# Start-up and layer-change reordering across the engines: first two slots, weight splits and second-layer weight loads

A Trainium2 kernel in raw Bass, reviewed for correctness before it was run.

## The reference

~~~python
import numpy as np
import jax
import jax.numpy as jnp
def _softmax(x, axis=-1):
    return jax.nn.softmax(x, axis=axis)
def _gelu(x):
    return jax.nn.gelu(x, approximate=True)
def _silu(x):
    return jax.nn.silu(x)
def _sigmoid(x):
    return jax.nn.sigmoid(x)
def _layernorm(x, axis=-1, eps=1e-05):
    m = jnp.mean(x, axis=axis, keepdims=True)
    v = jnp.var(x, axis=axis, keepdims=True)
    return (x - m) / jnp.sqrt(v + eps)
def _scatter_add(tgt, idx, src, axis=0):
    return tgt.at[idx].add(src)
def _segment_sum(src, seg, n):
    return jax.ops.segment_sum(src, seg, n)
kernel_name = 'mk_cond_seq_d2_seqx_r2_cb07d2'
def setup_inputs(seed: int=0):
    np.random.seed(seed)
    _w = jnp.asarray
    def _rec_inputs():
        import jax
        import jax.numpy as jnp
        _rk = jax.random.key(seed)
        x = -0.0003929 + 0.9999 * jax.random.normal(jax.random.fold_in(_rk, 1), (32, 128, 512), jnp.float32)
        _lenS = 128 - jax.random.randint(jax.random.fold_in(_rk, 7), (32,), 0, max(1, 128 // 4) + 1, jnp.int32)
        _lenS2 = 128 - jax.random.randint(jax.random.fold_in(_rk, 8), (32,), 0, max(1, 128 // 4) + 1, jnp.int32)
        cond_2048 = 0.00782532 + 1.00527 * jax.random.normal(jax.random.fold_in(_rk, 11), (32, 1024), jnp.float32)
        _validS = jnp.arange(128)[None, :] < _lenS[:, None]
        _validS2 = jnp.arange(128)[None, :] < _lenS2[:, None]
        _causal = jnp.tril(jnp.ones((128, 128), dtype=bool))
        mask_BxS_ik0 = jnp.where(jnp.broadcast_to(_validS[:, :], (32, 128)), 0, 1).astype(jnp.int32)
        mask_BxSx1_fk1 = jnp.where(jnp.ones((32, 128, 1), dtype=bool), 1.0, 0.0).astype(jnp.float32)
        return (x, cond_2048, mask_BxS_ik0, mask_BxSx1_fk1)
    x, cond_2048, mask_BxS_ik0, mask_BxSx1_fk1 = _rec_inputs()
    def _L0_cond_setup():
        import jax, jax.numpy as jnp
        import numpy as np
        H = 16
        LN_EPS = 1e-05
        def _layernorm(x, scale, bias):
            mu = jnp.mean(x, axis=-1, keepdims=True)
            var = jnp.var(x, axis=-1, keepdims=True)
            return (x - mu) * jax.lax.rsqrt(var + LN_EPS) * scale + bias
        key = jax.random.key(seed)
        ks = jax.random.split(key, 8)
        B, T, D, E = (4, 2048, 512, 1024)
        s = 0.02
        return {'x': jax.random.normal(ks[0], (B, T, D), jnp.float32), 'emb': jax.random.normal(ks[1], (B, E), jnp.float32), 'src_mask': jax.random.randint(ks[2], (B, T), 0, 2).astype(jnp.int32), 'norm_scale': jnp.ones((D,), jnp.float32), 'norm_bias': jnp.zeros((D,), jnp.float32), 'Wq': jax.random.normal(ks[3], (D, D), jnp.float32) * s, 'bq': jnp.zeros((D,), jnp.float32), 'Wk': jax.random.normal(ks[4], (D, D), jnp.float32) * s, 'bk': jnp.zeros((D,), jnp.float32), 'Wv': jax.random.normal(ks[5], (D, D), jnp.float32) * s, 'bv': jnp.zeros((D,), jnp.float32), 'film_emb_W': jax.random.normal(ks[6], (E, 2 * D), jnp.float32) * s, 'film_emb_b': jnp.zeros((2 * D,), jnp.float32), 'film_norm_scale': jnp.ones((D,), jnp.float32), 'film_norm_bias': jnp.zeros((D,), jnp.float32), 'film_out_W': jax.random.normal(ks[7], (D, D), jnp.float32) * s, 'film_out_b': jnp.zeros((D,), jnp.float32)}
    _L0_cond_all = _L0_cond_setup()
    _L0_cond_in = {k: v for k, v in _L0_cond_all.items() if k in ('norm_scale', 'norm_bias', 'Wq', 'bq', 'Wk', 'bk', 'Wv', 'bv', 'film_emb_W', 'film_emb_b', 'film_norm_scale', 'film_norm_bias', 'film_out_W', 'film_out_b')}
    del _L0_cond_all
    def _L1_cond_setup():
        import jax, jax.numpy as jnp
        import numpy as np
        B, T, D, H, TE = (4, 1024, 512, 8, 1024)
        EPS = 1e-05
        def _ln(x, w, b):
            m = jnp.mean(x, axis=-1, keepdims=True)
            v = jnp.mean((x - m) ** 2, axis=-1, keepdims=True)
            return (x - m) * jax.lax.rsqrt(v + EPS) * w + b
        key = jax.random.key(seed)
        ks = jax.random.split(key, 16)
        s = 0.02
        inp = {'x': jax.random.normal(ks[0], (B, T, D), jnp.float32), 'emb': jax.random.normal(ks[1], (B, TE), jnp.float32), 'src_mask': (jax.random.uniform(ks[2], (B, T, 1)) > 0.2).astype(jnp.float32), 'num_head': H, 'ln_w': jnp.ones((D,), jnp.float32), 'ln_b': jnp.zeros((D,), jnp.float32), 'Wq': jax.random.normal(ks[3], (D, D), jnp.float32) * s, 'bq': jnp.zeros((D,), jnp.float32), 'Wk': jax.random.normal(ks[4], (D, D), jnp.float32) * s, 'bk': jnp.zeros((D,), jnp.float32), 'Wv': jax.random.normal(ks[5], (D, D), jnp.float32) * s, 'bv': jnp.zeros((D,), jnp.float32), 'W_emb': jax.random.normal(ks[6], (TE, 2 * D), jnp.float32) * s, 'b_emb': jnp.zeros((2 * D,), jnp.float32), 'ln2_w': jnp.ones((D,), jnp.float32), 'ln2_b': jnp.zeros((D,), jnp.float32), 'W_out': jax.random.normal(ks[7], (D, D), jnp.float32) * s, 'b_out': jnp.zeros((D,), jnp.float32)}
        return inp
    _L1_cond_all = _L1_cond_setup()
    _L1_cond_in = {k: v for k, v in _L1_cond_all.items() if k in ('ln_w', 'ln_b', 'Wq', 'bq', 'Wk', 'bk', 'Wv', 'bv', 'W_emb', 'b_emb', 'ln2_w', 'ln2_b', 'W_out', 'b_out')}
    del _L1_cond_all
    return {'x': x, 'cond_2048': cond_2048, 'mask_BxS_ik0': mask_BxS_ik0, 'mask_BxSx1_fk1': mask_BxSx1_fk1, 'L0_cond_norm_scale': _L0_cond_in['norm_scale'], 'L0_cond_norm_bias': _L0_cond_in['norm_bias'], 'L0_cond_Wq': _L0_cond_in['Wq'], 'L0_cond_bq': _L0_cond_in['bq'], 'L0_cond_Wk': _L0_cond_in['Wk'], 'L0_cond_bk': _L0_cond_in['bk'], 'L0_cond_Wv': _L0_cond_in['Wv'], 'L0_cond_bv': _L0_cond_in['bv'], 'L0_cond_film_emb_W': _L0_cond_in['film_emb_W'], 'L0_cond_film_emb_b': _L0_cond_in['film_emb_b'], 'L0_cond_film_norm_scale': _L0_cond_in['film_norm_scale'], 'L0_cond_film_norm_bias': _L0_cond_in['film_norm_bias'], 'L0_cond_film_out_W': _L0_cond_in['film_out_W'], 'L0_cond_film_out_b': _L0_cond_in['film_out_b'], 'L1_cond_ln_w': _L1_cond_in['ln_w'], 'L1_cond_ln_b': _L1_cond_in['ln_b'], 'L1_cond_Wq': _L1_cond_in['Wq'], 'L1_cond_bq': _L1_cond_in['bq'], 'L1_cond_Wk': _L1_cond_in['Wk'], 'L1_cond_bk': _L1_cond_in['bk'], 'L1_cond_Wv': _L1_cond_in['Wv'], 'L1_cond_bv': _L1_cond_in['bv'], 'L1_cond_W_emb': _L1_cond_in['W_emb'], 'L1_cond_b_emb': _L1_cond_in['b_emb'], 'L1_cond_ln2_w': _L1_cond_in['ln2_w'], 'L1_cond_ln2_b': _L1_cond_in['ln2_b'], 'L1_cond_W_out': _L1_cond_in['W_out'], 'L1_cond_b_out': _L1_cond_in['b_out']}
def reference(x, cond_2048, mask_BxS_ik0, mask_BxSx1_fk1, L0_cond_norm_scale, L0_cond_norm_bias, L0_cond_Wq, L0_cond_bq, L0_cond_Wk, L0_cond_bk, L0_cond_Wv, L0_cond_bv, L0_cond_film_emb_W, L0_cond_film_emb_b, L0_cond_film_norm_scale, L0_cond_film_norm_bias, L0_cond_film_out_W, L0_cond_film_out_b, L1_cond_ln_w, L1_cond_ln_b, L1_cond_Wq, L1_cond_bq, L1_cond_Wk, L1_cond_bk, L1_cond_Wv, L1_cond_bv, L1_cond_W_emb, L1_cond_b_emb, L1_cond_ln2_w, L1_cond_ln2_b, L1_cond_W_out, L1_cond_b_out):
    import jax
    import jax.numpy as jnp
    def _L0_cond_ref(x, emb, src_mask, norm_scale, norm_bias, Wq, bq, Wk, bk, Wv, bv, film_emb_W, film_emb_b, film_norm_scale, film_norm_bias, film_out_W, film_out_b):
        import jax, jax.numpy as jnp
        import numpy as np
        H = 16
        LN_EPS = 1e-05
        def _layernorm(x, scale, bias):
            mu = jnp.mean(x, axis=-1, keepdims=True)
            var = jnp.var(x, axis=-1, keepdims=True)
            return (x - mu) * jax.lax.rsqrt(var + LN_EPS) * scale + bias
        B, T, D = x.shape
        dh = D // H
        xn = _layernorm(x, norm_scale, norm_bias)
        q = xn @ Wq + bq
        k = xn @ Wk + bk
        v = xn @ Wv + bv
        mask = (src_mask == 1)[:, :, None]
        k = jnp.where(mask, -jnp.inf, k)
        v = jnp.where(mask, 0.0, v)
        q = q.reshape(B, T, H, dh).transpose(0, 2, 1, 3)
        k = k.reshape(B, T, H, dh).transpose(0, 2, 1, 3)
        v = v.reshape(B, T, H, dh).transpose(0, 2, 1, 3)
        q = jax.nn.softmax(q, axis=-1)
        k = jax.nn.softmax(k, axis=2)
        attn = jnp.einsum('bhse,bhsd->bhed', k, v)
        y = jnp.einsum('bhtd,bhed->bhte', q, attn)
        y = y.transpose(0, 2, 1, 3).reshape(B, T, D)
        emb_out = jax.nn.silu(emb) @ film_emb_W + film_emb_b
        scale, shift = jnp.split(emb_out, 2, axis=-1)
        h = _layernorm(y, film_norm_scale, film_norm_bias) * (1.0 + scale[:, None, :]) + shift[:, None, :]
        h = jax.nn.silu(h) @ film_out_W + film_out_b
        return x + h
    def _L1_cond_ref(x, emb, src_mask, num_head, ln_w, ln_b, Wq, bq, Wk, bk, Wv, bv, W_emb, b_emb, ln2_w, ln2_b, W_out, b_out):
        import jax, jax.numpy as jnp
        import numpy as np
        B, T, D, H, TE = (4, 1024, 512, 8, 1024)
        EPS = 1e-05
        def _ln(x, w, b):
            m = jnp.mean(x, axis=-1, keepdims=True)
            v = jnp.mean((x - m) ** 2, axis=-1, keepdims=True)
            return (x - m) * jax.lax.rsqrt(v + EPS) * w + b
        b, t, d = x.shape
        h = num_head
        dh = d // h
        xn = _ln(x, ln_w, ln_b)
        q = xn @ Wq + bq
        k = xn @ Wk + bk + (1.0 - src_mask) * -1000000.0
        q = jax.nn.softmax(q.reshape(b, t, h, dh), axis=-1)
        k = jax.nn.softmax(k.reshape(b, t, h, dh), axis=1)
        v = ((xn @ Wv + bv) * src_mask).reshape(b, t, h, dh)
        att = jnp.einsum('bnhd,bnhl->bhdl', k, v)
        y = jnp.einsum('bnhd,bhdl->bnhl', q, att).reshape(b, t, d)
        emb_out = (jax.nn.silu(emb) @ W_emb + b_emb)[:, None, :]
        scale, shift = jnp.split(emb_out, 2, axis=2)
        hh = _ln(y, ln2_w, ln2_b) * (1.0 + scale) + shift
        hh = jax.nn.silu(hh) @ W_out + b_out
        return x + hh
    x = _L0_cond_ref(x, cond_2048, mask_BxS_ik0, L0_cond_norm_scale, L0_cond_norm_bias, L0_cond_Wq, L0_cond_bq, L0_cond_Wk, L0_cond_bk, L0_cond_Wv, L0_cond_bv, L0_cond_film_emb_W, L0_cond_film_emb_b, L0_cond_film_norm_scale, L0_cond_film_norm_bias, L0_cond_film_out_W, L0_cond_film_out_b)
    x = _L1_cond_ref(x, cond_2048, mask_BxSx1_fk1, 8, L1_cond_ln_w, L1_cond_ln_b, L1_cond_Wq, L1_cond_bq, L1_cond_Wk, L1_cond_bk, L1_cond_Wv, L1_cond_bv, L1_cond_W_emb, L1_cond_b_emb, L1_cond_ln2_w, L1_cond_ln2_b, L1_cond_W_out, L1_cond_b_out)
    return x
_drawn_inputs = setup_inputs
def setup_inputs(seed=0):
    import zlib
    import numpy as np
    out = dict(_drawn_inputs(seed))
    spreads = {'L0_cond_norm_scale': (1.0, 0.2),
     'L0_cond_norm_bias': (0.0, 0.1),
     'L0_cond_bq': (0.0, 0.285),
     'L0_cond_bk': (0.0, 0.8),
     'L0_cond_bv': (0.0, 0.1),
     'L0_cond_film_emb_b': (0.0, 0.1),
     'L0_cond_film_norm_scale': (1.0, 0.2),
     'L0_cond_film_norm_bias': (0.0, 0.289),
     'L0_cond_film_out_b': (0.0, 0.1),
     'L1_cond_ln_w': (1.0, 0.2),
     'L1_cond_ln_b': (0.0, 0.273),
     'L1_cond_bq': (0.0, 0.8),
     'L1_cond_bk': (0.0, 0.1),
     'L1_cond_bv': (0.0, 0.1),
     'L1_cond_b_emb': (0.0, 0.1),
     'L1_cond_ln2_w': (1.0, 0.2),
     'L1_cond_ln2_b': (0.0, 0.285),
     'L1_cond_b_out': (0.0, 0.1)}
    factors = {'L1_cond_Wq': 8.0}
    for name, (base, spread) in spreads.items():
        noise = np.random.default_rng([zlib.crc32(name.encode()), seed]).standard_normal(out[name].shape)
        drawn = base * np.exp(spread * noise) if base else spread * noise
        out[name] = jnp.asarray(drawn.astype(out[name].dtype))
    for name, factor in factors.items():
        out[name] = (out[name] * factor).astype(out[name].dtype)
    return out
~~~

## The kernel before

This version passed the check below.

Parts that the change does not touch are left out, as marked.

~~~python
from contextlib import ExitStack
import concourse.bass as bass
from concourse import mybir
F32 = mybir.dt.float32
F32R = mybir.dt.float32r
I32 = mybir.dt.int32
ALU = mybir.AluOpType
ACT = mybir.ActivationFunctionType
AX = mybir.AxisListType
P = 128
VECTORS = ["norm_scale", "norm_bias", "bk", "film_scale", "film_bias", "film_b"]
MATS = ["k", "v", "q", "o"]
EPS = 1e-5
BIG = 2.0 ** 127
HUGE = 3.0e38
def build_blocks(nc, x, cond, mask0, mask1, weights, film_w, vec_rows, bias_rows, out):
    B, T, D = x.shape
    E = cond.shape[1]
    C = D // P
    EC = E // P
    NT = 2 * B
    PAIR = 2 * T
    Q = P // 32
    HEAD = [D // 16, D // 8]
    NSTEP = NT
    VROWS = vec_rows.shape[0] // 2
# ... lines 27 to 33 left out
    with ctx:
        def sb(name, shape, dt=F32):
            return ctx.enter_context(nc.sbuf_tensor(name, shape, dt))
        def sem(name):
            return ctx.enter_context(nc.semaphore(name))
        X = sb("X", [P, B, D])
        WH = [sb(f"WH_{m}", [P, C, D], F32R) for m in MATS]
        WL = [sb(f"WL_{m}", [P, C, D], F32R) for m in MATS]
        STAGE = sb("STAGE", [P, C, D])
        XN = sb("XN", [P, 2, D])
        XS = sb("XS", [P, Q, 2, C, 32])
        XT = sb("XT", [P, Q, 2, C, 32])
        XF = [sb(f"XF{n}", [P, 2, PAIR]) for n in range(2)]
        XH = [sb(f"XH{n}", [P, C, PAIR], F32R) for n in range(2)]
        XL = [sb(f"XL{n}", [P, C, PAIR], F32R) for n in range(2)]
        SK = sb("SK", [P, 2, 4, T])
        KT = sb("KT", [P, Q, 2, 4, 32])
        EK = sb("EK", [P, Q, 2, 2, 2, 32])
        SQ = [sb(f"SQ{n}", [P, D]) for n in range(2)]
        VV = sb("VV", [P, 3, D])
        EQ = sb("EQ", [P, D])
        ATT = sb("ATT", [P, 2, 2 * (P + Q)])
        YN = sb("YN", [P, D])
        Z = sb("Z", [P, D])
        H = sb("H", [P, D])
        HH = sb("HH", [P, D], F32R)
        HL = sb("HL", [P, D], F32R)
        BB = sb("BB", [P, 3, D])
        MB = [sb(f"MB{n}", [P, PAIR]) for n in range(2)]
        ident = sb("ident", [P, P])
        VALID = [sb(f"VALID{l}", [P, B]) for l in range(2)]
        CT = sb("CT", [P, EC, B])
        G = sb("G", [P, C, B])
        U = sb("U", [P, C, B])
        FA = [sb(f"FA{l}", [P, C, B]) for l in range(2)]
        FC = [sb(f"FC{l}", [P, C, B]) for l in range(2)]
        VC = sb("VC", [P, 2 * VROWS])
        CP = sb("CP", [P, D])
        FOLD = sb("FOLD", [P, B])
        half = sb("half", [P, 1])
        RING = 8
        BNX, BNY = sb("BNX", [P, 6]), sb("BNY", [P, 6])
        MVX = sb("MVX", [P, RING, 2])
        RSX = sb("RSX", [P, RING])
        VEX = sb("VEX", [P, 1])
        NBX = sb("NBX", [P, RING])
        MVY = sb("MVY", [P, 2])
        RSY = sb("RSY", [P, 1])
        VEY = sb("VEY", [P, 1])
        KM = sb("KM", [P, 2, 2])
        KB = sb("KB", [P, 2, 2])
        KN = sb("KN", [P, 2, 2])
        SE = sb("SE", [P, 4])
        RE = sb("RE", [P, 4])
        NBY = sb("NBY", [P, 1])
        QM = sb("QM", [P, D // min(HEAD)])
        RQ = sb("RQ", [P, 16])
        XD = nc.dram_tensor("x_turned", [2, P, Q, 2 * C * 32], F32, kind="Internal").ap()
        KD = nc.dram_tensor("k_turned", [2, P, Q, 2 * C * 32], F32, kind="Internal").ap()
        ones = EK[:, 0, :, :, :, :].rearrange("p a t c n -> p (a t c n)")[:, 0:P]
        VR = H[0:2 * VROWS, 0:P]
        COND = KT[0:B, :, :, :, :].rearrange("b q h a n -> b (q h a n)")
        CTH = [Z[0:B, :], EQ[0:B, :]]
        MI = SQ[1][0:B, 0:T].bitcast(I32)
        MF = SQ[1][0:B, T:2 * T]
        MT = SQ[1][0:B, 2 * T:3 * T]
        STAGES = [STAGE, X[:, 8:12, :], X[:, 12:16, :]] + [STAGE] * 5
        FQ = 2 * D // 4
        FILM0 = X[:, 16:32, :].rearrange("p (k h) n -> p k (h n)", h=2)
        FILM1 = STAGE[:, :, :].rearrange("p c (h n) -> p (c h) n", h=2)
        PS = ctx.enter_context(nc.psum_tensor("PS", [P, 8, 512], F32))
        B_K, B_VO, B_Q, B_XK, B_TQ, B_TY, B_Y = 0, 1, 2, 3, 4, 5, 6
        B_ATT = B_XK
        B_X = [B_XK, B_Y]
        XLOADS = [(0, 1), (1, 1), (2, 2), (4, 4), (8, 4), (12, 4)] + [(n, 2) for n in range(16, B, 2)]
# ... lines 109 to 137 left out
        dve_yr, dve_ystat, act_yn = sem("dve_yr"), sem("dve_ystat"), sem("act_yn")
        dve_mask_rows, dve_valid = sem("dve_mask_rows"), sem("dve_valid")
        dve_h, dve_hl, dve_film, dve_own = sem("dve_h"), sem("dve_hl"), sem("dve_film"), sem("dve_own")
        def vec(l, name, c0=0, n=C):
            r = l * VROWS + row_of[name] + c0
            return VC[:, r:r + n]
        def x_load_of(tile):
            return next(n for n, (a, k) in enumerate(XLOADS) if a <= tile < a + k)
        FILM_STEPS = [(0, 0, D), (0, D, D)] + [(1, n * FQ, FQ) for n in range(4)]
        FILM_SLOTS = [1, 2, 6, 9, 12, 15]
        FIRST = 2
        def placed(g):
            return 16 * Q * (g // 2 + 1)
        def placed_x(g):
            return 16 * Q * ((g - FIRST) // 2 + 1)
        def wait_x_low(eng, m):
            if m > 0:
                eng.wait_ge(dve_xl, min(m, 2 * FIRST))
            if m > 2 * FIRST:
                eng.wait_ge(pool_xl, m - 2 * FIRST)
        def stats_at(s):
            return [4, 5] if s == 0 else [s + 5] if s + 5 < NT else []
        def norm_at(s):
            return stats_at(s)
        def keys_at(s):
            return [NT - 1] if s == NT - 2 else []
        def block_turn_at(s):
            g = (s + 3) // 2
            return [g] if s % 2 == 1 and FIRST <= g < NT // 2 else []
        LOW_ON_DVE = [range(C), range(C), [1, 2, 3], [], range(2), range(3), range(2), []]
        SPLIT_FIRST, SPLIT_LAST, SPLIT_END = {B: [5]}, {B - 1: [4], B: [6]}, {1: [3], 34: [7]}
        LAST_USE = {4: pe_k, 5: pe_v, 6: pe_q, 7: pe_o}
        SLOTS = range(NT)
        t0, t1, t2 = NT - 3, NT - 2, NT - 1
        DRAIN = [("add_x", t0 - 1), ("queries", t2), ("norm_y", t0), ("turn", t1), ("attention", t1), ("heads", t1),
                 ("turn_y", t0), ("turn", t2), ("film", t0), ("mix", t1), ("y", t1), ("attention", t2), ("heads", t2),
                 ("h", t0), ("norm_y", t1), ("mix", t2), ("turn_y", t1), ("film", t1), ("h_low", t0), ("output", t0),
                 ("y", t2), ("h", t1), ("norm_y", t2), ("turn_y", t2), ("film", t2), ("h_low", t1), ("output", t1),
                 ("add_x", t0), ("h", t2), ("add_x", t1), ("h_low", t2), ("output", t2), ("add_x", t2)]
        def bank_out(o):
            return {t1: B_K, t2: B_Q}.get(o, B_VO)
        def wait_weights(eng, w, c):
            if w >= 4:
                eng.wait_ge(ld_wc[w - 4][c], 16)
            elif c == 0:
                eng.wait_ge(ld_w[w], 16)
        def low_on_pool(w):
            return [c for c in range(C) if c not in LOW_ON_DVE[w]]
        def split_low(eng, w, chunks):
            for c in chunks:
                wait_weights(eng, w, c)
                eng.wait_ge(act_w, C * w + c + 1)
                eng.tensor_tensor(WL[w % 4][:, c, :], STAGES[w][:, c, :], WH[w % 4][:, c, :].bitcast(F32),
                                  ALU.subtract).then_inc(low_w[w][c], 1)
        def load_mask(eng, g):
            l, r = divmod(g, B // 2)
            src = (mask0, mask1)[l].rearrange("(g t) n -> g (t n)", t=2)[r:r + 1]
            dst = MB[g % 2][:, :].bitcast(I32) if l == 0 else MB[g % 2][:, :]
            eng.dma_start(dst, src.partition_broadcast(P)).then_inc(ld_mb[g % 2], 16)
        block = ctx.enter_context(nc.Block())
        @block.sync
        def _(eng):
            def load_x(n):
                a, k = XLOADS[n]
                eng.dma_start(X[:, a:a + k, :], x[a:a + k].rearrange("b t d -> t b d")).then_inc(ld_x[n], 16)
            def load_w(w):
                src = weights[w // 4][w % 4].rearrange("(c p) n -> p c n", p=P)
                if w < 4:
                    eng.dma_start(STAGES[w][:, :, :], src).then_inc(ld_w[w], 16)
                else:
                    for c in range(C):
                        if w > 4:
                            eng.wait_ge(low_w[w - 1][c], 1)
                        eng.dma_start(STAGE[:, c, :], src[:, c, :]).then_inc(ld_wc[w - 4][c], 16)
            def load_film(n):
                l, a, k = FILM_STEPS[n]
                dst = FILM0[:, :, a:a + k] if l == 0 else FILM1
                eng.dma_start(dst, film_w[l].rearrange("(k p) n -> p k n", p=P)[:, :, a:a + k]).then_inc(ld_film[n], 16)
            def wait_split(w):
                for c in range(C):
                    eng.wait_ge(low_w[w][c], 1)
            def load_second_bias(r, used):
                eng.wait_ge(used, B)
                eng.dma_start(BB[:, r, :], bias_rows[3 + r:4 + r].partition_broadcast(P)).then_inc(ld_bias[3 + r], 16)
            def place_x(g):
                n = g - FIRST
                eng.wait_ge(dve_xs, n + 1)
                eng.dma_start(XD[g % 2], XS[:, :, :, :, :].rearrange("p q t c n -> p q (t c n)")).then_inc(st_xd[g % 2], 16)
                eng.wait_ge(st_xd[g % 2], 16 * (n // 2 + 1))
                eng.wait_ge(act_xf, 2 * g)
                src = XD[g % 2].rearrange("(q f) a r -> a f q r", q=Q)
                for fq in range(Q):
                    eng.dma_start(XT[32 * fq:32 * fq + 32, :, :, :, :].rearrange("p q t c n -> p q (t c n)"), src[fq])\
                       .then_inc(ld_xt[g % 2], 16)
            def place_keys(g):
# ... lines 233 to 235 left out
                if g > 0:
                    eng.wait_ge(pe_att, 2 * g)
                src = KD[g % 2].rearrange("(f t) a r -> a t f r", f=Q)
                for tq in range(Q):
                    eng.dma_start(EK[32 * tq:32 * tq + 32, :, :, :, :, :].rearrange("p f h t c n -> p f (h t c n)"), src[tq])\
                       .then_inc(ld_ek[g % 2], 16)
            def store(b):
                eng.wait_ge(dve_x, B + b + 1)
                eng.dma_start(out[b], X[:, b, :]).then_inc(st_out, 16)
            load_x(0)
            load_x(1)
            load_w(0)
            load_w(1)
            load_w(2)
            load_x(2)
            for r in range(3):
                eng.dma_start(BB[:, r, :], bias_rows[r:r + 1].partition_broadcast(P)).then_inc(ld_bias[r], 16)
            load_film(0)
            load_x(3)
            load_film(1)
            wait_split(0)
            load_w(3)
            wait_split(1)
            load_x(4)
            wait_split(2)
            load_x(5)
            for s in range(1, NT):
                if s >= B + 4:
                    store(s - B - 4)
                if s % 2 == 0 and s + 2 < NT:
                    eng.wait_ge(dve_ka, s)
                    load_mask(eng, s // 2 + 1)
                for g in block_turn_at(s):
                    place_x(g)
                if s == B - 1:
                    load_w(5)
                    load_second_bias(0, dve_v)
                if s == B:
                    load_second_bias(2, pool_bo)
                    load_w(6)
                    load_second_bias(1, dve_q)
                if s == B + 1:
                    load_w(7)
                if s % 2 == 1 and s < NT - 2:
                    place_keys(s // 2)
                if s == NT - 2:
                    place_keys(NT // 2 - 1)
                if s == 3:
                    eng.wait_ge(pe_film, 2)
                    wait_split(3)
                if 3 <= s < 11:
                    load_x(s + 3)
                for n in range(2, 6):
                    if s == FILM_SLOTS[n - 1] + 1:
                        eng.wait_ge(pe_film, n)
                        load_film(n)
                if s == FILM_SLOTS[-1] + 1:
                    eng.wait_ge(pe_film, 6)
                    load_w(4)
            for b in range(B - 4, B):
                store(b)
            eng.wait_ge(st_out, 16 * B)
        @block.gpsimd
        def _(eng):
            eng.memset(ident[:, :], 0.0).then_inc(pool_own, 1)
            eng.wait_ge(pool_own, 1)
            eng.affine_select(out=ident[:, :], in_=ident[:, :], compare_op=ALU.not_equal, fill=1.0,
                              base=0, pattern=[[-1, P]], channel_multiplier=1).then_inc(pool_const, 1)
            eng.memset(half[:, :], -0.5).then_inc(pool_const, 1)
            eng.memset(ones, 1.0).then_inc(pool_const, 1)
            eng.memset(ATT[:, :, :], 0.0).then_inc(pool_const, 1)
            eng.wait_ge(pool_const, 2)
            own = [1]
            def root(var, plus, out_):
                eng.tensor_scalar(plus, var, EPS, None, ALU.add).then_inc(pool_own, 1)
                own[0] += 1
                eng.wait_ge(pool_own, own[0])
                return eng.tensor_tensor(out_, plus, half[:, :], ALU.pow)
            def root_x(n):
                eng.wait_ge(dve_stat, n + 1)
                r = n % RING
                if n - RING >= 2 * FIRST:
                    eng.wait_ge(act_xn, n - RING - 2 * FIRST + 1)
                if n < 2 * FIRST:
                    root(MVX[:, r, 1:2], VEX[:, :], RSX[:, r:r + 1]).then_inc(pool_x, 1)
                else:
# ... lines 322 to 335 left out
            def add_bo(i):
# ... lines 337 to 339 left out
                else:
                    eng.wait_ge(act_xn, i - 2 * FIRST + 1)
                if b == 0:
                    eng.wait_ge(ld_bias[3 * l + 2], 16)
                eng.tensor_tensor(X[:, b, :], X[:, b, :], BB[:, 2, :], ALU.add).then_inc(pool_bo, 1)
            def queries(i):
                w = HEAD[i // B]
# ... lines 347 to 393 left out
        def _(eng):
            eng.dma_start(VR, vec_rows).then_inc(ld_vec, 16)
            load_mask(eng, 0)
            eng.dma_start(COND, cond).then_inc(ld_cond, 16)
            eng.dma_start(MI, mask0).then_inc(ld_mask, 16)
            eng.dma_start(MF, mask1).then_inc(ld_mask, 16)
            load_mask(eng, 1)
            def split_high(w, chunks=range(C)):
                if w in LAST_USE:
                    eng.wait_ge(LAST_USE[w], B)
                for c in chunks:
                    wait_weights(eng, w, c)
                    eng.activation(WH[w % 4][:, c, :], STAGES[w][:, c, :], ACT.Copy).then_inc(act_w, 1)
            def exp_k(i):
                eng.wait_ge(dve_ka, i + 1)
                p = i % 2
# ... lines 410 to 418 left out
            def exp_q(j):
                eng.wait_ge(pe_tq, j + 1)
                eng.wait_ge(pe_y, j)
                eng.activation(EQ[:, :], PS[:, B_TQ, :], ACT.Exp).then_inc(act_eq, 1)
            def film(o):
                l, b = divmod(o, B)
                eng.wait_ge(pe_ty, o + 1)
                eng.wait_ge(dve_film, 2 if l == 0 else 6)
                eng.wait_ge(dve_h, o)
                for c in range(C):
# ... lines 429 to 433 left out
                eng.activation(H[:, :], Z[:, :], ACT.Tanh).then_inc(act_t, 1)
            def values(i):
                l, b = divmod(i, B)
                eng.wait_ge(dve_v, i + 1)
                eng.wait_ge(dve_mask, 1)
                v = VV[:, i % 3, :]
                eng.activation(v, v, ACT.Copy, scale=VALID[l][:, b:b + 1]).then_inc(act_v, 1)
            def heads(j):
                eng.wait_ge(pe_att, j + 1)
# ... lines 443 to 450 left out
            def h_high(o):
                eng.wait_ge(dve_h, o + 1)
                eng.wait_ge(pe_o, o)
                eng.activation(HH[:, :], H[:, :], ACT.Copy).then_inc(act_hh, 1)
            def x_turned(m):
                g, p = divmod(m, 2)
                l = g // (B // 2)
# ... lines 458 to 476 left out
                eng.activation(XH[g % 2][:, 2 * p:2 * p + 2, :], XF[p][:, :, :], ACT.Copy).then_inc(act_xh, 1)
            def norm_x(n):
                g, t = divmod(n, 2)
                eng.wait_ge(pool_x, n + 1)
                if g == FIRST:
                    eng.wait_ge(pe_a, 2 * FIRST)
                else:
                    eng.wait_ge(dve_xs, g - FIRST)
                r = n % RING
                eng.activation(XN[:, t, :], X[:, n % B, :], ACT.Identity, bias=NBX[:, r:r + 1],
                               scale=RSX[:, r:r + 1]).then_inc(act_xn, 1)
            x_turned(0)
            x_turned(1)
            split_high(0)
            split_high(1)
            eng.wait_ge(ld_cond, 16)
            for n in range(2):
                eng.activation(CTH[n], COND[:, n * D:n * D + D], ACT.Tanh, scale=0.5).then_inc(act_cond, 1)
            split_high(2)
            for s in SLOTS:
                i, j, o, m = s, s - 2, s - 3, s + 2
                if 0 <= o:
                    norm_y(o)
                for w in SPLIT_FIRST.get(s, []):
                    split_high(w)
                if s in FILM_SLOTS:
                    conditioning_sums(FILM_SLOTS.index(s))
                if s < 2:
                    exp_k(i)
                if s != 1 and m < NSTEP:
                    x_turned(m)
                if s == 0:
                    x_turned(m + 1)
                if 0 <= j:
                    exp_q(j)
                if 0 <= o:
                    film(o)
                if 2 <= s < NT - 1:
                    exp_k(i)
                if 0 <= j:
                    heads(j)
                if 0 <= o:
                    h_high(o)
                values(i)
                for w in SPLIT_LAST.get(s, []):
                    split_high(w)
                for n in keys_at(s):
                    exp_k(n)
                for n in norm_at(s):
                    norm_x(n)
                for w in SPLIT_END.get(s, []):
                    split_high(w)
            for stage, n in DRAIN:
                if stage == "turn":
                    exp_q(n)
                elif stage == "heads":
                    heads(n)
                elif stage == "norm_y":
                    norm_y(n)
                elif stage == "film":
                    film(n)
                elif stage == "h":
                    h_high(n)
        @block.tensor
        def _(eng):
            def bank(b, a=0, n=512):
                return PS[:, b, a:a + n]
            def split_product(dst, left, right, fresh=None):
                for c in range(C):
                    if fresh is not None:
                        eng.wait_ge(low_w[fresh][c], 1)
                    if fresh == 0 and c % 2 == 0:
                        eng.wait_ge(act_xh, c // 2 + 1)
                        eng.wait_ge(dve_xl, c // 2 + 1)
# ... lines 551 to 553 left out
                return mm
            def keys(i):
                g, p = divmod(i, 2)
                l = i // B
# ... lines 558 to 562 left out
                for cc in range(2):
# ... lines 564 to 566 left out
                    mm = split_product(dst, ws, xs, fresh=(4 * l if i % B == 0 and cc == 0 else None))
                mm.then_inc(pe_k, 1)
            def project_x(i, mat, dst, done):
                l, g, t = i // B, i // 2, i % 2
                xs = [lambda c: XH[g % 2][:, c, t * T:t * T + T], lambda c: XL[g % 2][:, c, t * T:t * T + T]]
                ws = [lambda c: WH[mat][:, c, :], lambda c: WL[mat][:, c, :]]
                split_product(dst, xs, ws, fresh=(4 * l + mat if i % B == 0 else None)).then_inc(done, 1)
            def values(i):
                eng.wait_ge(dve_v, i)
                if i >= 4:
                    eng.wait_ge(dve_x, i - 3)
                project_x(i, 1, bank(B_VO), pe_v)
            def queries(i):
                eng.wait_ge(dve_q, i)
                eng.wait_ge(act_cp, sum(s <= i for s in FILM_SLOTS))
                project_x(i, 2, bank(B_Q), pe_q)
            def turn_queries(j):
                eng.wait_ge(pool_q, j + 1)
                eng.wait_ge(act_eq, j)
                for c in range(C):
                    mm = eng.transpose(bank(B_TQ, c * P, P), SQ[j % 2][:, c * P:c * P + P], ident[:, :])
                mm.then_inc(pe_tq, 1)
            def turn_y(o):
                eng.wait_ge(act_yn, o + 1)
                eng.wait_ge(act_z, o)
                eng.wait_ge(dve_film, sum(s < o + 3 for s in FILM_SLOTS))
                for c in range(C):
                    mm = eng.transpose(bank(B_TY, c * P, P), YN[:, c * P:c * P + P], ident[:, :])
                mm.then_inc(pe_ty, 1)
            def attention(j):
                l, g, t = j // B, j // 2, j % 2
# ... lines 598 to 603 left out
                for c in range(C):
                    for f in range(0, P, 32):
# ... lines 606 to 608 left out
                        mm = eng.matmul(PS[f:f + 32, B_ATT, c * P + a:c * P + a + w],
                                        vs if l == 0 else ks, ks if l == 0 else vs,
                                        start=True, stop=True, tile_position=(0, f))
                mm.then_inc(pe_att, 1)
            def mix(j):
                eng.wait_ge(act_eq, j + 1)
                eng.wait_ge(act_att, j + 1)
                eng.wait_ge(dve_yr, j)
                if j == 0:
                    eng.wait_ge(act_xf, 2 * FIRST)
                if j >= B:
                    eng.wait_ge(dve_ones, 1)
                W = P + Q
                for c in range(C):
                    mm = eng.matmul(bank(B_Y + c // 2, (c % 2) * W, W), EQ[:, c * P:c * P + P],
                                    ATT[:, c // 2, (c % 2) * W:(c % 2 + 1) * W], start=True, stop=True)
                mm.then_inc(pe_y, 1)
            def output(o):
                l = o // B
                eng.wait_ge(act_hh, o + 1)
                eng.wait_ge(dve_hl, o + 1)
                eng.wait_ge(dve_v, min(o + 4, NT))
                if o == NT - 3:
                    eng.wait_ge(dve_x, o)
                hs = [lambda c: HH[:, c * P:c * P + P], lambda c: HL[:, c * P:c * P + P]]
                ws = [lambda c: WH[3][:, c, :], lambda c: WL[3][:, c, :]]
                split_product(bank(bank_out(o)), hs, ws, fresh=(4 * l + 3 if o % B == 0 else None)).then_inc(pe_o, 1)
            def turn_x(m):
                g, p = divmod(m, 2)
                eng.wait_ge(dve_xn, m + 1)
                if m >= 2:
                    eng.wait_ge(act_xf, m - 1)
                for cc in range(2):
                    for t in range(2):
                        f = (2 * p + cc) * P
                        mm = eng.transpose(bank(B_X[p], cc * PAIR + t * T, T), XN[:, t, f:f + P], ident[:, :])
                mm.then_inc(pe_a, 1)
            def conditioning(n):
                l, a, k = FILM_STEPS[n]
                eng.wait_ge(ld_film[n], 16)
                eng.wait_ge(dve_cond, 2)
                eng.wait_ge(dve_q, FILM_SLOTS[n])
                w = FILM0[:, :, a:a + k] if l == 0 else FILM1
                for c in range(EC):
                    g = c % 4
                    mm = eng.matmul(PS[g * B:(g + 1) * B, B_Q, 0:k], CT[:, c, :], w[:, c, :],
                                    start=(c < 4), stop=(c >= EC - 4), tile_position=(0, g * B))
                mm.then_inc(pe_film, 1)
            def conditioning_fold(n):
                eng.wait_ge(act_cp, n + 1)
                eng.wait_ge(act_z, max(FILM_SLOTS[n] - 2, 0))
                for c in range(FILM_STEPS[n][2] // P):
                    mm = eng.matmul(bank(B_TY, c * B, B), CP[:, c * P:c * P + P], FOLD[:, :], start=True, stop=True)
                mm.then_inc(pe_fold, 1)
            eng.wait_ge(pool_const, 4)
            eng.wait_ge(ld_vec, 16)
            n = 2 * VROWS
            eng.transpose(bank(B_TY, 0, n), VR, ident[0:n, 0:n]).then_inc(pe_vec, 1)
            turn_x(0)
            turn_x(1)
            for s in SLOTS:
                i, j, o, m = s, s - 2, s - 3, s + 2
                if s < NT - 1:
                    keys(i)
                if s in FILM_SLOTS:
                    conditioning(FILM_SLOTS.index(s))
                if 0 <= j:
                    turn_queries(j)
                if 0 <= o:
                    turn_y(o)
                values(i)
                for n in keys_at(s):
                    keys(n)
                if 0 <= j:
                    attention(j)
                if s == 0:
                    eng.wait_ge(dve_mask_rows, 1)
                    for l in range(2):
                        mm = eng.transpose(bank(B_TY, (EC + l) * B, B), MT if l == 0 else MF, ident[0:B, 0:B])
                    mm.then_inc(pe_valid, 1)
                if s in FILM_SLOTS:
                    conditioning_fold(FILM_SLOTS.index(s))
                if s != B:
                    queries(i)
                if s == 0:
                    turn_x(2)
                    turn_x(3)
                    eng.wait_ge(dve_valid, 1)
                    eng.matmul(bank(B_TQ, 0, B), ones, VALID[0][:, :], start=True, stop=True).then_inc(pe_count, 1)
                    eng.wait_ge(dve_cond, 1)
                    for k in range(EC):
                        mm = eng.transpose(bank(B_TY, k * B, B), COND[:, k * P:k * P + P], ident[0:B, 0:B])
                    mm.then_inc(pe_cond, 1)
                if 0 <= j:
                    mix(j)
                if 0 <= o:
                    output(o)
                if s == B:
                    queries(i)
            for stage, n in DRAIN:
                if stage == "turn":
                    turn_queries(n)
                elif stage == "attention":
                    attention(n)
                elif stage == "mix":
                    mix(n)
                elif stage == "turn_y":
                    turn_y(n)
                elif stage == "output":
                    output(n)
        @block.vector
        def _(eng):
# ... lines 721 to 725 left out
            def stat_x(n):
# ... lines 727 to 735 left out
                eng.wait_ge(dve_stat, n + 1)
            def norm_x(m):
                g, p = divmod(m, 2)
                eng.wait_ge(pool_x, 2 * g + 2)
# ... lines 740 to 748 left out
            def turn_blocks(g):
                eng.wait_ge(act_xn, 2 * (g - FIRST) + 2)
                if g > FIRST:
                    eng.wait_ge(st_xd[(g - 1) % 2], 16 * ((g - 1 - FIRST) // 2 + 1))
                for t in range(2):
                    ins = eng.transpose(XS[:, :, t, :, :].rearrange("p q c n -> p c q n"),
                                        XN[:, t, :].rearrange("p (c q n) -> p c q n", c=C, q=Q))
                ins.then_inc(dve_xs, 1)
            def x_low(m):
# ... lines 758 to 762 left out
                eng.tensor_tensor(XL[g % 2][:, dst, :], XF[p][:, :, :], XH[g % 2][:, dst, :].bitcast(F32),
                                  ALU.subtract).then_inc(dve_xl, 1)
            def keys(i):
                l, g, p = i // B, i // 2, i % 2
                eng.wait_ge(pe_k, i + 1)
# ... lines 768 to 777 left out
                eng.tensor_tensor(KN[:, :, :], bk, KB[:, :, :], ALU.subtract).then_inc(dve_ka, 1)
            def normalise_keys(i):
                eng.wait_ge(act_ek, i + 1)
                sk = SK[:, i % 2, :, :]
# ... lines 782 to 791 left out
            def queries(i):
# ... lines 793 to 796 left out
                if i >= 2:
                    eng.wait_ge(pe_tq, i - 1)
                eng.tensor_tensor(SQ[i % 2][:, :], PS[:, B_Q, :], BB[:, 1, :], ALU.add).then_inc(dve_q, 1)
                eng.wait_ge(dve_q, i + 1)
                sq = SQ[i % 2][:, :].rearrange("p (h n) -> p h n", n=w)
                eng.wait_ge(pool_q, i)
                eng.tensor_reduce(QM[:, 0:D // w], sq, AX.X, ALU.max).then_inc(dve_qm, 1)
            def values(i):
                eng.wait_ge(pe_v, i + 1)
                if i % B == 0:
                    eng.wait_ge(ld_bias[3 * (i // B)], 16)
                if i >= 3:
                    eng.wait_ge(pe_att, i - 2)
                eng.tensor_tensor(VV[:, i % 3, :], PS[:, B_VO, :], BB[:, 0, :], ALU.add).then_inc(dve_v, 1)
            def second_ones():
                w = HEAD[1]
# ... lines 813 to 818 left out
            def zero_attention():
                eng.wait_ge(act_xf, 2 * FIRST)
                eng.memset(PS[:, B_ATT, :], 0.0).then_inc(dve_zero, 1)
            def mixed(j):
# ... lines 823 to 844 left out
            def add_x(o):
                eng.wait_ge(pe_o, o + 1)
                b = o % B
                eng.wait_ge(pool_bo, o + 1)
                eng.tensor_tensor(X[:, b, :], PS[:, bank_out(o), :], X[:, b, :], ALU.add).then_inc(dve_x, 1)
            def conditioning(n):
                l, a, k = FILM_STEPS[n]
                c0, cn = a % D // P, k // P
# ... lines 853 to 878 left out
            def start_valid():
                eng.wait_ge(pe_valid, 1)
                eng.tensor_copy(VALID[1][:, :], PS[:, B_TY, (EC + 1) * B:(EC + 2) * B])
                eng.tensor_copy(VALID[0][:, :], PS[:, B_TY, EC * B:(EC + 1) * B]).then_inc(dve_valid, 1)
            def start_cond():
                eng.wait_ge(act_cond, 2)
                for n in range(2):
                    half_c = COND[:, n * D:n * D + D]
                    ins = eng.scalar_tensor_tensor(out=half_c, in0=CTH[n], scalar=1.0, in1=half_c,
                                                   op0=ALU.add, op1=ALU.mult)
                ins.then_inc(dve_cond, 1)
            def start_count():
                eng.wait_ge(pe_count, 1)
                u = U[:, 0, :]
                then(eng.tensor_scalar(u, PS[:, B_TQ, 0:B], 0.0, HUGE, ALU.is_equal, ALU.mult))
                then(eng.tensor_scalar(u, u, HUGE, 0.0, ALU.mult, ALU.mult))
                eng.wait_ge(dve_valid, 1)
                eng.tensor_tensor(VALID[0][:, :], VALID[0][:, :], u, ALU.add).then_inc(dve_mask, 1)
                eng.wait_ge(pe_cond, 1)
                eng.tensor_scalar(CT[:, :, :], PS[:, B_TY, 0:EC * B].rearrange("p (k b) -> p k b", k=EC), 0.5, None,
                                  ALU.mult).then_inc(dve_cond, 1)
            start()
            stat_x(0)
            stat_x(1)
            eng.wait_ge(pe_vec, 1)
            eng.tensor_copy(VC[:, :], PS[:, B_TY, 0:2 * VROWS]).then_inc(dve_vec, 1)
            norm_x(0)
            norm_x(1)
            x_low(0)
            x_low(1)
            split_low(eng, 0, range(C))
            start_masks()
            split_low(eng, 1, LOW_ON_DVE[1])
            stat_x(2)
            stat_x(3)
            split_low(eng, 2, LOW_ON_DVE[2])
            norm_x(2)
            norm_x(3)
            for s in SLOTS:
                i, j, o, m = s, s - 2, s - 3, s + 2
                if s >= 4:
                    add_x(s - 4)
                if s >= 1:
                    queries(s - 1)
                for w in SPLIT_FIRST.get(s, []):
                    split_low(eng, w, LOW_ON_DVE[w])
                for g in block_turn_at(s) if s > 1 else []:
                    turn_blocks(g)
                if s < NT - 1:
                    keys(i)
                if s == 0:
                    values(i)
                    start_valid()
                    start_cond()
                    x_low(2)
                    normalise_keys(i)
                    start_count()
                    x_low(3)
                for n in stats_at(s):
                    stat_x(n)
                if 0 <= o:
                    h_mul(o)
                if s > 0:
                    values(i)
                if j == B:
                    second_ones()
                if 0 < s < NT - 1:
                    normalise_keys(i)
                if 0 <= o:
                    h_low(o)
                for w in SPLIT_LAST.get(s, []):
                    split_low(eng, w, LOW_ON_DVE[w])
                if s in FILM_SLOTS:
                    conditioning(FILM_SLOTS.index(s))
                if s < NT - 1:
                    turn_keys(i)
                for n in keys_at(s):
                    keys(n)
                if 0 <= j:
                    mixed(j)
                for n in keys_at(s):
                    normalise_keys(n)
                    turn_keys(n)
                if s == 1:
# ... lines 963 to 978 left out
def kernel(**inputs):
# ... lines 980 to 1004 left out
    ap = {k[3:]: nc.dram_tensor(k, v.shape, mybir.dt.from_np(v.dtype), kind="ExternalInput").ap()
          for k, v in arrays.items()}
    out = nc.dram_tensor("out_x", a["x"].shape, F32, kind="ExternalOutput").ap()
# ... lines 1008 to 1013 left out
~~~

## The change

The change shortens the ramp before the steady pipeline. DVE consumes the first key product before finishing the weight splits, and the second pair's turning, the mask count and the conditioning transposes move from slot 0 to slot 1. Statistics for tiles 4 and 5 move with them, and DVE takes two chunks of the fourth weight's low split from Pool. On the sync queue, key placement goes ahead of the early X loads. The layer-2 value weight is loaded from the ACT queue so that it no longer waits behind other sync work.

~~~diff
--- before.py
+++ after.py
@@ -155,17 +155,17 @@
                 eng.wait_ge(dve_xl, min(m, 2 * FIRST))
             if m > 2 * FIRST:
                 eng.wait_ge(pool_xl, m - 2 * FIRST)
         def stats_at(s):
-            return [4, 5] if s == 0 else [s + 5] if s + 5 < NT else []
+            return [] if s == 0 else [4, 5, 6] if s == 1 else [s + 5] if s + 5 < NT else []
         def norm_at(s):
             return stats_at(s)
         def keys_at(s):
             return [NT - 1] if s == NT - 2 else []
         def block_turn_at(s):
             g = (s + 3) // 2
             return [g] if s % 2 == 1 and FIRST <= g < NT // 2 else []
-        LOW_ON_DVE = [range(C), range(C), [1, 2, 3], [], range(2), range(3), range(2), []]
+        LOW_ON_DVE = [range(C), range(C), [1, 2, 3], range(2), range(2), range(3), range(2), []]
         SPLIT_FIRST, SPLIT_LAST, SPLIT_END = {B: [5]}, {B - 1: [4], B: [6]}, {1: [3], 34: [7]}
         LAST_USE = {4: pe_k, 5: pe_v, 6: pe_q, 7: pe_o}
         SLOTS = range(NT)
         t0, t1, t2 = NT - 3, NT - 2, NT - 1
@@ -188,8 +188,14 @@
                 wait_weights(eng, w, c)
                 eng.wait_ge(act_w, C * w + c + 1)
                 eng.tensor_tensor(WL[w % 4][:, c, :], STAGES[w][:, c, :], WH[w % 4][:, c, :].bitcast(F32),
                                   ALU.subtract).then_inc(low_w[w][c], 1)
+        def load_second(eng, w):
+            src = weights[1][w % 4].rearrange("(c p) n -> p c n", p=P)
+            for c in range(C):
+                if w > 4:
+                    eng.wait_ge(low_w[w - 1][c], 1)
+                eng.dma_start(STAGE[:, c, :], src[:, c, :]).then_inc(ld_wc[w - 4][c], 16)
         def load_mask(eng, g):
             l, r = divmod(g, B // 2)
             src = (mask0, mask1)[l].rearrange("(g t) n -> g (t n)", t=2)[r:r + 1]
             dst = MB[g % 2][:, :].bitcast(I32) if l == 0 else MB[g % 2][:, :]
@@ -200,16 +206,10 @@
             def load_x(n):
                 a, k = XLOADS[n]
                 eng.dma_start(X[:, a:a + k, :], x[a:a + k].rearrange("b t d -> t b d")).then_inc(ld_x[n], 16)
             def load_w(w):
-                src = weights[w // 4][w % 4].rearrange("(c p) n -> p c n", p=P)
-                if w < 4:
-                    eng.dma_start(STAGES[w][:, :, :], src).then_inc(ld_w[w], 16)
-                else:
-                    for c in range(C):
-                        if w > 4:
-                            eng.wait_ge(low_w[w - 1][c], 1)
-                        eng.dma_start(STAGE[:, c, :], src[:, c, :]).then_inc(ld_wc[w - 4][c], 16)
+                src = weights[0][w].rearrange("(c p) n -> p c n", p=P)
+                eng.dma_start(STAGES[w][:, :, :], src).then_inc(ld_w[w], 16)
             def load_film(n):
                 l, a, k = FILM_STEPS[n]
                 dst = FILM0[:, :, a:a + k] if l == 0 else FILM1
                 eng.dma_start(dst, film_w[l].rearrange("(k p) n -> p k n", p=P)[:, :, a:a + k]).then_inc(ld_film[n], 16)
@@ -254,33 +254,35 @@
             load_x(3)
             load_film(1)
             wait_split(0)
             load_w(3)
-            wait_split(1)
-            load_x(4)
-            wait_split(2)
-            load_x(5)
             for s in range(1, NT):
                 if s >= B + 4:
                     store(s - B - 4)
                 if s % 2 == 0 and s + 2 < NT:
                     eng.wait_ge(dve_ka, s)
                     load_mask(eng, s // 2 + 1)
-                for g in block_turn_at(s):
+                for g in block_turn_at(s) if s > 1 else []:
                     place_x(g)
-                if s == B - 1:
-                    load_w(5)
-                    load_second_bias(0, dve_v)
-                if s == B:
-                    load_second_bias(2, pool_bo)
-                    load_w(6)
-                    load_second_bias(1, dve_q)
-                if s == B + 1:
-                    load_w(7)
                 if s % 2 == 1 and s < NT - 2:
                     place_keys(s // 2)
                 if s == NT - 2:
                     place_keys(NT // 2 - 1)
+                if s == 1:
+                    place_x(FIRST)
+                    wait_split(1)
+                    load_x(4)
+                if s == 2:
+                    wait_split(2)
+                    load_x(5)
+                if s == B - 1:
+                    load_second_bias(0, dve_v)
+                if s == B:
+                    load_second_bias(2, pool_bo)
+                    load_second_bias(1, dve_q)
+                    load_second(eng, 6)
+                if s == B + 1:
+                    load_second(eng, 7)
                 if s == 3:
                     eng.wait_ge(pe_film, 2)
                     wait_split(3)
                 if 3 <= s < 11:
@@ -290,9 +292,9 @@
                         eng.wait_ge(pe_film, n)
                         load_film(n)
                 if s == FILM_SLOTS[-1] + 1:
                     eng.wait_ge(pe_film, 6)
-                    load_w(4)
+                    load_second(eng, 4)
             for b in range(B - 4, B):
                 store(b)
             eng.wait_ge(st_out, 16 * B)
         @block.gpsimd
@@ -498,16 +500,19 @@
                 if 0 <= o:
                     norm_y(o)
                 for w in SPLIT_FIRST.get(s, []):
                     split_high(w)
+                if s < 2:
+                    exp_k(i)
+                if s == 1:
+                    values(0)
                 if s in FILM_SLOTS:
                     conditioning_sums(FILM_SLOTS.index(s))
-                if s < 2:
-                    exp_k(i)
-                if s != 1 and m < NSTEP:
+                if s == 0:
+                    x_turned(2)
+                    x_turned(3)
+                if s > 2 and m < NSTEP:
                     x_turned(m)
-                if s == 0:
-                    x_turned(m + 1)
                 if 0 <= j:
                     exp_q(j)
                 if 0 <= o:
                     film(o)
@@ -516,11 +521,16 @@
                 if 0 <= j:
                     heads(j)
                 if 0 <= o:
                     h_high(o)
-                values(i)
+                if s > 0:
+                    values(i)
+                if s == 2:
+                    x_turned(m)
                 for w in SPLIT_LAST.get(s, []):
                     split_high(w)
+                if s == B - 1:
+                    load_second(eng, 5)
                 for n in keys_at(s):
                     exp_k(n)
                 for n in norm_at(s):
                     norm_x(n)
@@ -669,15 +679,26 @@
             for s in SLOTS:
                 i, j, o, m = s, s - 2, s - 3, s + 2
                 if s < NT - 1:
                     keys(i)
-                if s in FILM_SLOTS:
+                if s == 1:
+                    turn_x(2)
+                    turn_x(3)
+                    eng.wait_ge(dve_valid, 1)
+                    eng.matmul(bank(B_TQ, 0, B), ones, VALID[0][:, :], start=True, stop=True).then_inc(pe_count, 1)
+                    eng.wait_ge(dve_cond, 1)
+                    for k in range(EC):
+                        mm = eng.transpose(bank(B_TY, k * B, B), COND[:, k * P:k * P + P], ident[0:B, 0:B])
+                    mm.then_inc(pe_cond, 1)
+                elif s in FILM_SLOTS:
                     conditioning(FILM_SLOTS.index(s))
                 if 0 <= j:
                     turn_queries(j)
                 if 0 <= o:
                     turn_y(o)
                 values(i)
+                if s == 1:
+                    conditioning(0)
                 for n in keys_at(s):
                     keys(n)
                 if 0 <= j:
                     attention(j)
@@ -689,17 +710,8 @@
                 if s in FILM_SLOTS:
                     conditioning_fold(FILM_SLOTS.index(s))
                 if s != B:
                     queries(i)
-                if s == 0:
-                    turn_x(2)
-                    turn_x(3)
-                    eng.wait_ge(dve_valid, 1)
-                    eng.matmul(bank(B_TQ, 0, B), ones, VALID[0][:, :], start=True, stop=True).then_inc(pe_count, 1)
-                    eng.wait_ge(dve_cond, 1)
-                    for k in range(EC):
-                        mm = eng.transpose(bank(B_TY, k * B, B), COND[:, k * P:k * P + P], ident[0:B, 0:B])
-                    mm.then_inc(pe_cond, 1)
                 if 0 <= j:
                     mix(j)
                 if 0 <= o:
                     output(o)
@@ -908,13 +920,12 @@
             x_low(1)
             split_low(eng, 0, range(C))
             start_masks()
             split_low(eng, 1, LOW_ON_DVE[1])
+            keys(0)
+            split_low(eng, 2, LOW_ON_DVE[2])
             stat_x(2)
             stat_x(3)
-            split_low(eng, 2, LOW_ON_DVE[2])
-            norm_x(2)
-            norm_x(3)
             for s in SLOTS:
                 i, j, o, m = s, s - 2, s - 3, s + 2
                 if s >= 4:
                     add_x(s - 4)
@@ -923,17 +934,20 @@
                 for w in SPLIT_FIRST.get(s, []):
                     split_low(eng, w, LOW_ON_DVE[w])
                 for g in block_turn_at(s) if s > 1 else []:
                     turn_blocks(g)
-                if s < NT - 1:
+                if 0 < s < NT - 1:
                     keys(i)
                 if s == 0:
                     values(i)
                     start_valid()
+                    norm_x(2)
+                    norm_x(3)
                     start_cond()
+                    normalise_keys(i)
+                if s == 1:
+                    start_count()
                     x_low(2)
-                    normalise_keys(i)
-                    start_count()
                     x_low(3)
                 for n in stats_at(s):
                     stat_x(n)
                 if 0 <= o:
~~~

## The check

The check is the build for the chip, then a run in the instruction-level simulator with its race detector on. The run must end, and the outputs must be finite and agree with the reference within bounds. The ways it can end:

A. it passes
B. a data race: two accesses to the same memory (SBUF, PSUM or DRAM) that nothing orders, a PSUM bank conflict among them
C. a semaphore race: a wait that different increments can meet, or an increment or clear that is not ordered with a wait and can change what the wait sees
D. deadlock or hang: instructions wait on each other for ever, whether the build finds the cycle, the simulator stops, or the run times out
E. NaN or inf turns up in an output or on the way
F. wrong values: finite, but they differ from the reference by more than the check allows
G. a read of memory that was never written or still holds another tile's data, or an access out of bounds
H. the build refuses the kernel: no space, an operand or instruction that the hardware rules do not allow, or a check of the builder such as low-precision accumulation
I. the chip stops the program with an error

## The review, before the run

**Highest risk: KT, which also holds COND.** `COND = KT[0:B, ...]` covers all 1024 columns of KT on partitions 0–31.
- Its last readers are the eight PE transposes that end in `pe_cond`.
- Its next writer is DVE's `turn_keys(0)`, which stages turned keys in KT for `place_keys`.

Before the change, slot 0 of DVE ran `start_count()`, which contains `eng.wait_ge(pe_cond, 1)`, ahead of `turn_keys(0)`. That program order protected COND.

After the change, the transposes sit in PE slot 1 behind `keys(1)`, `turn_x(2)` and `turn_x(3)`. `start_count()` sits in DVE slot 1. `if s < NT - 1: turn_keys(i)` still runs in slot 0.

DVE slot 0 is now values, start_valid, norm_x(2), norm_x(3), start_cond, normalise_keys(0), turn_keys(0). PE's only tie to COND is `eng.wait_ge(dve_cond, 1)`, raised by `start_cond` before `turn_keys(0)`. No visible edge orders the KT write and the COND reads.

In the layout `b q h a n`, keys half h=0 covers columns 256q to 256q+127. Those are exactly the even-k slices `COND[:, k*P:k*P+P]`, so four of eight transposes are exposed.

The body of `turn_keys` is not shown. A wait on `pe_cond` there would close this without deadlock, because PE reaches `pe_cond` without needing `turn_keys(0)`. The old order made such a wait unnecessary, and similar aliases here (CTH in Z/EQ, masks in SQ[1]) appear to rely on transitive order. This place deserves the least trust.

**ones in EK.** `place_keys(0)` overwrites it. If, as the layout suggests, that waits for both key halves, `turn_keys(1)` follows `start_count` in DVE slot 1, which waited `pe_count`. Safe.

**B_TQ and B_TY.** `conditioning(0)` on PE waits `dve_cond` ≥ 2, raised after DVE has read the count and COND results. The fold and `turn_queries(0)` come later on PE. Safe.

**B_Q.** `conditioning(0)` waits `dve_q` ≥ 1, and `queries(0)` opens DVE slot 1. Safe.

**Early `keys(0)` on DVE.** It needs PE's `keys(0)`, which needs split 0, `act_xh` and `dve_xl` up to 2. All are produced earlier. No cycle.

**ACT slots 0 and 1.** `x_turned(2)` and `x_turned(3)` wait for `turn_x(2)` and `turn_x(3)` in PE slot 1, and PE's visible waits up to there depend only on `exp_k(0)` and earlier work. `values(0)` now follows `exp_k(1)` and waits `dve_mask`, which DVE slot 1 supplies. `x_turned(4)` after `values(2)` closes no visible cycle.

**Statistics and norms.** Tiles 4, 5 and 6 are still produced once, in order. `norm_x(6)` needs `dve_xs` ≥ 1 from `turn_blocks(2)`, which needs only `norm_x(4)` and `norm_x(5)`.

**Split 3.** Pool now takes chunks 2 and 3, so DVE must run split 3 for chunks 0 and 1. The visible DVE loops cover SPLIT_FIRST and SPLIT_LAST; a SPLIT_END loop must be in the omitted tail after `if s == 1:`. Without it, `wait_split(3)` hangs. It must also follow `turn_blocks(2)`, since ACT's `split_high(3)` comes after `norm_x(6)`. This is the second doubt.

**Second-layer loads.** `load_second(eng, 5)` on ACT waits `low_w[4][c]` after `split_high(4)`. DVE's and Pool's shares need no later ACT work that is visible. STAGE is overwritten per chunk only after its low split. Weight 6 waits behind bias 1, needing `dve_q` ≥ 32, which comes before split 5 on DVE. Each `ld_wc` semaphore still gets one 16.

**X loads.** `load_x(4)` and `load_x(5)` still follow `wait_split(1)` and `wait_split(2)`. Tile 8's statistics are taken in slot 3, so the later load only delays.

**Shapes, dtypes and numerics.** These are unchanged. If the KT overwrite happens, half the conditioning input becomes key data, but the race detector should report first.

Chances: A 16%, B 67%, C 2%, D 8%, E 1%, F 4%, G 1%, H 1%, I 0%.
Forecast: B.

## The result

The version failed with a data race.

~~~text
RaceCondition: Single-core race (core 0)
WRITE(KT) without proper synchronization with prior op READ(KT) which is PE instruction #93, but this WRITE is only synchronized with PE instructions through #47.
Prior Instruction I-5026 :  PE Matmult wait:S[dve_cond]>=1 out=[dt.float32@PS_set+2560:[[4096, 128], [1, 32]]] in=[dt.float32@ident_set:[[128, 32], [1, 32]], dt.float32@KT_set:[[1024, 32], [1, 128]]] start_tensor_calc=True stop_tensor_calc=True is_transpose=True tile_size=(32, 128) tile_position=(0, 0) 
Current Instruction I-12297 : DVE StreamTranspose wait:S[dve_kn]>=1 out=[dt.float32@KT_set:[[1024, 128], [32, 4], [256, 4], [1, 32]]] in=[dt.float32@SK_set:[[1024, 128], [1, 512]]]  update:S[dve_kt]++1
~~~

## The repair

A later version passed the same check. Against the failing version:

~~~diff
--- before.py
+++ after.py
@@ -86,19 +86,19 @@
         SE = sb("SE", [P, 4])
         RE = sb("RE", [P, 4])
         NBY = sb("NBY", [P, 1])
         QM = sb("QM", [P, D // min(HEAD)])
         RQ = sb("RQ", [P, 16])
         XD = nc.dram_tensor("x_turned", [2, P, Q, 2 * C * 32], F32, kind="Internal").ap()
         KD = nc.dram_tensor("k_turned", [2, P, Q, 2 * C * 32], F32, kind="Internal").ap()
         ones = EK[:, 0, :, :, :, :].rearrange("p a t c n -> p (a t c n)")[:, 0:P]
         VR = H[0:2 * VROWS, 0:P]
-        COND = KT[0:B, :, :, :, :].rearrange("b q h a n -> b (q h a n)")
+        COND = XS[0:B, :, :, :, :].rearrange("b q t c n -> b (q t c n)")
         CTH = [Z[0:B, :], EQ[0:B, :]]
         MI = SQ[1][0:B, 0:T].bitcast(I32)
         MF = SQ[1][0:B, T:2 * T]
         MT = SQ[1][0:B, 2 * T:3 * T]
         STAGES = [STAGE, X[:, 8:12, :], X[:, 12:16, :]] + [STAGE] * 5
         FQ = 2 * D // 4
         FILM0 = X[:, 16:32, :].rearrange("p (k h) n -> p k (h n)", h=2)
         FILM1 = STAGE[:, :, :].rearrange("p c (h n) -> p (c h) n", h=2)
         PS = ctx.enter_context(nc.psum_tensor("PS", [P, 8, 512], F32))
~~~

## Why

**The fault.** `COND = KT[0:B, :, :, :, :].rearrange("b q h a n -> b (q h a n)")` keeps the conditioning input in the first 32 partitions of KT until PE has transposed it. The first later writer of KT is DVE's `turn_keys(0)`, in slot 0.

In the version before, DVE ran `start_count()` in slot 0, ahead of `turn_keys(0)`. That function contains `eng.wait_ge(pe_cond, 1)`, and `pe_cond` is raised by the last of the eight COND transposes. The wait was written there to read the transposed result out of PSUM. Through DVE program order it also kept `turn_keys(0)` behind the last reader of COND.

The change moves the transposes to PE's slot 1 and `start_count()` to DVE's slot 1. `if s < NT - 1: turn_keys(i)` stays as it was, so in slot 0 it now comes before the `pe_cond` wait. The transposes wait for `eng.wait_ge(dve_cond, 1)`, which `start_cond()` raises earlier in the same DVE slot, so nothing orders them against the KT write either.

**The message.**
- The write waits on `S[dve_kn]>=1`, reads SK at offset 0 and writes KT at offset 0. That is `turn_keys(0)`.
- The read waits on `S[dve_cond]>=1`, writes PS+2560 = 5·512 (bank B_TY, column 0) and reads KT at offset 0. That is the k = 0 transpose of COND.
- The write's pattern `[32, 4], [256, 4], [1, 32]` covers columns 256q to 256q+127. The read covers columns 0 to 127, so they overlap. Slices k = 2, 4 and 6 overlap the write in the same way; the odd slices do not.

**The PE numbers.** Let each chunk of a split product take n matmuls; the lines that fix n are left out.
- PE starts with 1 transpose of VR and 8 from `turn_x(0)` and `turn_x(1)`. Slot 0 adds 8n for `keys(0)`, 4n for `values(0)` and 2 mask transposes. The total is 11 + 12n, which is 47 at n = 3.
- From there to the first COND transpose come `queries(0)` 4n, `keys(1)` 8n, 8 from `turn_x(2)` and `turn_x(3)`, 1 count matmul, then the transpose itself. At n = 3 that is 47 + 46 = 93.

Both numbers fit the same n. So #47 is the mask transpose that raises `pe_valid`, awaited in `start_valid()`. This is the last PE instruction DVE knew to be finished, 46 short of the one that matters.

**The repair.** Its single line moves COND into XS, which has the same 1024 columns. The first overwriter of COND is then `turn_blocks(2)`, the first writer of XS after the `cond` load and `start_cond()`.
- It waits for `act_xn` ≥ 2, hence for ACT's `norm_x(4)` and `norm_x(5)`. These need Pool's roots, which need `stat_x(4)` and `stat_x(5)`.
- DVE issues those statistics in slot 1 after `start_count()` has passed its `pe_cond` wait.

All eight transposes' reads of COND are therefore finished before `turn_blocks(2)` writes XS. This is a real order, so the repair cures the fault rather than silencing the check. KT no longer has an earlier reader to protect.

The ACT-queue weight load, the new `LOW_ON_DVE` entry, the early `keys(0)` on DVE and the moved X loads have no part in the fault. The repair leaves them as they are, and that version passed.

**Not settled.** The message calls the read the prior op, so it does not show that any value went wrong in that run. The body of `turn_keys` is not shown, but the message rules out any wait there that reaches PE #93. Keeping COND in KT and adding a `pe_cond` wait before `turn_keys(0)` might also work (not run); it would hold DVE's slot 0 behind PE's slot 1.

## On a chip

Yes, it can do harm: the Trainium skill's page "Trainium Architecture — The Big Picture" says engines run in parallel and meet only through semaphores, and calls unsynchronised access to the same memory a real hazard. If DVE's write lands first, PE transposes key data in place of conditioning columns in slices 0, 2, 4 and 6, and the scale and shift of both layers go wrong without an error. Which order a chip would take is not shown.

## The review in hindsight

The review named the fault and the letter. The deciding step was to name the last readers and the next writer of the bytes behind an alias and then ask where the old order came from: "Before the change, slot 0 of DVE ran `start_count()`, which contains `eng.wait_ge(pe_cond, 1)`, ahead of `turn_keys(0)`. That program order protected COND." It then checked the opposite direction and found that PE's wait on `dve_cond` is met before the write.

Its column arithmetic matches the message: half h=0 covers columns 256q to 256q+127, so the even-k slices are exposed, and the tool reports k = 0. It rightly left open a hidden wait in `turn_keys`; the message closes that point, since the write knows PE only through #47.

Its second doubt, that DVE might have no SPLIT_END loop and `wait_split(3)` would hang, is closed by the repaired version. That version passed without touching those lines.

## What to carry to other kernels

When a wait moves to a later place in an engine's stream, list everything that engine does between the old place and the new one, since each write there may have relied on that wait. Do this first for buffers that share bytes under another name: for each alias, name the last reader under the old name, the first writer under the new one, and the semaphore between them. A wait placed to read one buffer may be the only thing that guards another.
